# A change to a kernel

A Trainium2 kernel in raw Bass. Each change is traced through the code before it is run; then its result is given, and at the end why.

## The inputs

From the reference program:

~~~python
kernel_name = 'mk_flamingo_gated_d1_seqx_r2_3f8e64'
~~~

The reference program's inputs, by name, type and shape:

~~~text
x: float32 [16, 512, 512]
ctx_1024: float32 [16, 512, 512]
g_xattn: float32 [1]
g_ffn: float32 [1]
L0_xattn_w_q: float32 [512, 512]
L0_xattn_b_q: float32 [512]
L0_xattn_w_k: float32 [512, 512]
L0_xattn_b_k: float32 [512]
L0_xattn_w_v: float32 [512, 512]
L0_xattn_b_v: float32 [512]
L0_xattn_w_o: float32 [512, 512]
L0_xattn_b_o: float32 [512]
L0_ffn_gate_w: float32 [8, 512]
L0_ffn_w1: float32 [8, 512, 1024]
L0_ffn_w2: float32 [8, 1024, 512]
L0_ffn_w3: float32 [8, 512, 1024]
~~~

## The kernel

This version passes the check below. Parts that the changes do not touch are left out, as marked.

~~~python
from contextlib import ExitStack
import concourse.bass as bass
from concourse import mybir
F32 = mybir.dt.float32
F32R = mybir.dt.float32r
BF16 = mybir.dt.bfloat16
I32 = mybir.dt.int32
U32 = mybir.dt.uint32
ALU = mybir.AluOpType
ACT = mybir.ActivationFunctionType
AX_X = mybir.AxisListType.X
P = 128
EPS = 1e-5
RW = 528
TILE = 256
HEADS = 16
def project_qkv(nc, x, ctx_t, wq_t, wk_t, wv_t, bq, bk, ident_dram, q_parts, k_parts, v_raw):
    B, S, D = x.shape
    KT = D // P
    MT = D // P
    TT = S // P
    HD = q_parts.shape[3]
    GH = P // HD
    SENT = 2 * GH * 16
    with ExitStack() as ctx:
        def sb(name, shape, dt=F32):
            return ctx.enter_context(nc.sbuf_tensor(name, shape, dt))
        def sem(name):
            return ctx.enter_context(nc.semaphore(name))
        w_raw = sb("w_raw", [P, 3, KT, D])
        w_hi = sb("w_hi", [P, 3, KT, D], F32R)
        w_lo = sb("w_lo", [P, 3, KT, D], F32R)
        WQ, WK, WV = range(3)
        bias = sb("bias", [P, 2, MT])
        ident = sb("ident_a", [P, P])
# ... lines 36 to 44 left out
        var_eps = sb("var_eps", [P, TT])
        rstd = sb("rstd", [P, TT])
        neg_half = sb("neg_half", [P, TT])
        ctx_raw = sb("ctx_raw", [P, KT, S])
        ctx_hi = sb("ctx_hi", [P, KT, S], F32R)
        ctx_lo = sb("ctx_lo", [P, KT, S], F32R)
        xn_hi = sb("xn_hi", [P, KT, S], F32R)
        xn_lo = sb("xn_lo", [P, KT, S], F32R)
        kst_hi = sb("kst_hi", [P, MT, S], F32R)
        kst_lo = sb("kst_lo", [P, MT, S], F32R)
        qst_hi = sb("qst_hi", [P, MT, S], F32R)
        qst_lo = sb("qst_lo", [P, MT, S], F32R)
# ... lines 57 to 63 stand in the diff
        x_loaded = sem("x_loaded")
        ctx_loaded = sem("ctx_loaded")
        stats_ready = sem("stats_ready")
        halves_ready = sem("halves_ready")
        moments_ready = sem("moments_ready")
        var_eps_ready = sem("var_eps_ready")
        rstd_ready = sem("rstd_ready")
        xn_ready = sem("xn_ready")
        ctx_hi_ready = sem("ctx_hi_ready")
        ctx_lo_ready = sem("ctx_lo_ready")
        turned = sem("turned")
        xn_hi_ready = sem("xn_hi_ready")
        xn_lo_ready = sem("xn_lo_ready")
        projected = sem("projected")
        hi_out = sem("hi_out")
        lo_out = sem("lo_out")
        v_out = sem("v_out")
        k_stored = sem("k_stored")
        q_stored = sem("q_stored")
        v_stored = sem("v_stored")
# ... lines 84 to 96 stand in the diff
                for g in range(GH):
                    sp.dma_start(heads[g, part], tile[g * HD:g * HD + HD].bitcast(F32)).then_inc(stored, 16)
            def batch(b, last):
                if not last:
# ... lines 101 to 107 stand in the diff
                store_heads(k_parts, b, 1, kst_lo, k_stored)
                sp.wait_ge(v_out, TT * b + TT)
                sp.dma_start(v_raw[b].rearrange("(t p) d -> p t d", p=P), vst[:]).then_inc(v_stored, 16)
                sp.wait_ge(hi_out, 2 * MT * b + 2 * MT)
# ... lines 112 to 118 stand in the diff
            sp.wait_ge(k_stored, SENT * B + SENT)
            sp.wait_ge(q_stored, SENT * B + SENT)
            sp.wait_ge(v_stored, 16 * B + 16)
        @block.gpsimd
        def _(pool):
            pool.memset(neg_half[:], -0.5).then_inc(pow_const_ready, 1)
            pool.wait_ge(pow_const_ready, 1)
            with pool.Fori(0, B) as b:
                pool.wait_ge(var_eps_ready, b + 1)
# ... lines 128 to 135 stand in the diff
            act.sem_inc(v_stored, 16)
            def split_ctx(b):
                act.wait_ge(ctx_loaded, 16 * b + 16)
                act.activation(ctx_hi[:], ctx_raw[:], ACT.Copy).then_inc(ctx_hi_ready, 1)
            def batch(b, last):
                act.wait_ge(k_stored, SENT * b + SENT)
                for m in range(MT):
                    act.wait_ge(projected, 3 * MT * b + m + 1)
                    act.activation(kst_hi[:, m], proj[:, m], ACT.Identity, bias=bias[:, 1, m:m + 1]).then_inc(hi_out, 1)
                for k in range(KT):
                    act.wait_ge(turned, KT * b + k + 1)
                    act.activation(xn_hi[:, k], turn[:, k], ACT.Copy).then_inc(xn_hi_ready, 1)
                if not last:
                    act.wait_ge(projected, 3 * MT * b + 2 * MT)
                    split_ctx(b + 1)
                act.wait_ge(q_stored, SENT * b + SENT)
# ... lines 152 to 165 stand in the diff
                dve.tensor_tensor(ctx_lo[:], ctx_raw[:], ctx_hi[:].bitcast(F32), ALU.subtract).then_inc(ctx_lo_ready, 1)
            def norm(b):
                dve.wait_ge(x_loaded, 16 * b + 16)
                for t in range(TT):
                    dve.bn_stats(stats[:, t], x_tok[:, t]).then_inc(stats_ready, 1)
                dve.wait_ge(stats_ready, TT * b + TT)
                even, odd = stats[:, :, 0:3], stats[:, :, 3:6]
                dve.tensor_tensor(mean_sum[:], even[:, :, 1], odd[:, :, 1], ALU.add).then_inc(halves_ready, 1)
                dve.tensor_tensor(mean_gap[:], even[:, :, 1], odd[:, :, 1], ALU.subtract).then_inc(halves_ready, 1)
                dve.tensor_tensor(square_sum[:], even[:, :, 2], odd[:, :, 2], ALU.add).then_inc(halves_ready, 1)
                dve.wait_ge(halves_ready, 3 * b + 3)
                dve.tensor_scalar(mean[:], mean_sum[:], 0.5, None, ALU.mult).then_inc(moments_ready, 1)
# ... lines 178 to 187 left out
            def batch(b, last):
                dve.wait_ge(k_stored, SENT * b + SENT)
                for m in range(MT):
                    dve.wait_ge(hi_out, 2 * MT * b + m + 1)
                    lo_part(kst_lo[:, m], proj[:, m], bias[:, 1, m:m + 1], kst_hi[:, m])
                for k in range(KT):
                    dve.wait_ge(xn_hi_ready, KT * b + k + 1)
                    dve.tensor_tensor(xn_lo[:, k], turn[:, k], xn_hi[:, k].bitcast(F32), ALU.subtract).then_inc(xn_lo_ready, 1)
                dve.wait_ge(v_stored, 16 * b + 16)
                for t in range(TT):
                    dve.wait_ge(projected, 3 * MT * b + MT + t + 1)
                    dve.tensor_copy(vst[:, t], proj[:, t]).then_inc(v_out, 1)
                if not last:
                    split_ctx(b + 1)
                    norm(b + 1)
                dve.wait_ge(q_stored, SENT * b + SENT)
# ... lines 204 to 211 stand in the diff
        @block.tensor
        def _(pe):
            def product(out, left, right):
                for k in range(KT):
                    (lh, ll), (rh, rl) = left(k), right(k)
                    pe.matmul(out, lh, rh, start=(k == 0), stop=False)
                    pe.matmul(out, ll, rh, start=False, stop=False)
                    last = pe.matmul(out, lh, rl, start=False, stop=(k == KT - 1))
# ... lines 220 to 237 stand in the diff
                            lambda k: (w_hi[:, WV, k], w_lo[:, WV, k]))
                pe.wait_ge(xn_lo_ready, KT * b + KT)
                for m in range(MT):
                    pe.wait_ge(v_out, TT * b + m + 1)
                    product(proj[:, m], weight(WQ, m), lambda k: (xn_hi[:, k], xn_lo[:, k]))
            batch(0)
            with pe.Fori(1, B) as b:
                batch(b)
def attend_and_route(nc, x, q_parts, k_parts, v_raw, wo_t, bv, bo, gates, gate_w_t, consts, x1_rows, rows, counts,
                     heads=HEADS):
    B, S, D = x.shape
    H = heads
    HD = D // H
    SCALE = HD ** -0.5
    KB = S // P
    TT = S // P
    KT = D // P
    GH = P // HD
    NG = H // GH
    E = gate_w_t.shape[1]
    VW = 3 * HD
    DVE_LO = (3,)
    SK = 3 * HD
    HALF = H // 2
    with ExitStack() as ctx:
        def sb(name, shape, dt=F32):
            return ctx.enter_context(nc.sbuf_tensor(name, shape, dt))
        def sem(name):
            return ctx.enter_context(nc.semaphore(name))
# ... lines 267 to 271 left out
        ident = cst[:, 0:P]
# ... lines 273 to 284 left out
        kst = sb("kst", [P, H, S], F32R)
        v_in = sb("v_in", [P, KB, HALF * HD])
        v_sb = [sb(f"v_{i}", [P, KB, HALF * VW + P - VW], F32R) for i in range(2)]
        m_cols = sb("m_cols", [P, 2, KB])
        p_full = sb("p_full", [P, KB, S])
        p_hi = sb("p_hi", [P, KB, S], F32R)
        p_lo = sb("p_lo", [P, KB, S], F32R)
# ... lines 292 to 323 left out
        const_ready = sem("const_ready")
        bias_ps_ready = sem("bias_ps_ready")
# ... lines 326 to 365 left out
        const_set = sem("const_set")
        gate_ready = sem("gate_ready")
        bias_ready = sem("bias_ready")
# ... lines 369 to 373 left out
        def at_least(eng, semaphore, value):
            if not (isinstance(value, int) and value <= 0):
                eng.wait_ge(semaphore, value)
        def f32(ap):
            return ap.bitcast(F32)
        def head_exists(b, h):
            if isinstance(b, int):
                return 0 <= H * b + h < H * B
            return True
        def past_first(b):
            return not isinstance(b, int) or b >= 2
        def wait_lo(eng, w, kb):
            if kb in DVE_LO:
                eng.wait_ge(p_lo_dve, len(DVE_LO) * w + DVE_LO.index(kb) + 1)
            else:
                others = [k for k in range(KB) if k not in DVE_LO]
                eng.wait_ge(p_lo_pool, len(others) * w + others.index(kb) + 1)
        def make_lo(eng, w, kb):
            eng.wait_ge(exp_done, KB * w + kb + 1)
            eng.tensor_tensor(p_lo[:, kb, :], p_full[:, kb, :], f32(p_hi[:, kb, :]), ALU.subtract).then_inc(
                p_lo_dve if kb in DVE_LO else p_lo_pool, 1)
        def v_part(i, part):
            return v_sb[i][:, :, 0:HALF * VW].rearrange("p k (h c) -> p k h c", c=VW)[:, :, :, part * HD:part * HD + HD]
        def group_exists(b, n):
            return not isinstance(b, int) or 0 <= NG * b + n < NG * B
        PROJECT_AT = [divmod(27 + 4 * t + g, KB) for t in range(TT) for g in range(NG)]
        RESIDUAL_AT = [divmod(31 + 4 * t, KB) for t in range(TT)]
        MOMENTS_AT, *NORM_AT = [divmod(44 + n, KB) for n in range(3)]
        TURN_AT = [divmod(48 + 2 * k, KB) for k in range(KT)]
        X2T_AT = [divmod(49 + 2 * k, KB) for k in range(KT)]
        LOGITS_AT = [divmod(55 + k, KB) for k in range(KT)]
        TAKE_LOGITS_AT, TURN_LOGITS_AT, SCORES_AT, EXP_AT, MASK_AT = [divmod(59 + n, KB) for n in range(5)]
        RANK_AT, SLOTS_AT = (0, 3), (1, 1)
        block = ctx.enter_context(nc.Block())
        def run(eng, slot):
# ... lines 409 to 411 left out
            with eng.Fori(2, B) as b:
# ... lines 413 to 419 left out
        def _(sp):
            for dst, src in ((wo_raw[:], wo_t.rearrange("(k p) n -> p k n", p=P)),
                             (gw[:], gate_w_t.rearrange("(k p) e -> p k e", p=P)),
                             (cst[:], consts), (gate_raw[:], gates), (bv_sb[:], bv), (bo_sb[:], bo)):
                sp.dma_start(dst, src).then_inc(const_loaded, 16)
            def load_stacks(b, h):
                q_h, k_h = [parts[b, h:h + 2].rearrange("h c r s -> (c r) h s") for parts in (q_parts, k_parts)]
                hs = slice(h, h + 2)
                for dst, src in ((qst[0:2 * HD, hs, :], q_h), (qst[2 * HD:SK, hs, :], q_h[0:HD]),
                                 (kst[0:HD, hs, :], k_h[0:HD]), (kst[HD:SK, hs, :], k_h)):
                    sp.dma_start(f32(dst), src).then_inc(stack_loaded[h // GH], 16)
            def load_v(b, i):
                src = v_raw[b].rearrange("(k p) d -> p k d", p=P)[:, :, i * HALF * HD:(i + 1) * HALF * HD]
                sp.dma_start(v_in[:], src).then_inc(v_loaded, 16)
# ... lines 434 to 436 left out
            sp.wait_ge(const_set, 1)
            sp.dma_start(x1_rows[B * S:B * S + 2 * P, :].rearrange("(p j) d -> p (j d)", j=2), zero_rows.rearrange("p j d -> p (j d)")).then_inc(pads_stored, 16)
            def slot(b, h, prefetch=True):
                first, tail = isinstance(b, int) and b == 0, isinstance(b, int) and b >= B
                u, c = H * b + h, b - 1
                if h == 0 and not first:
                    if isinstance(b, int) and b == 1:
# ... lines 444 to 448 left out
                def stack_head():
                    z, j = u - 4, (h - 4) % GH
                    if j == 0:
                        at_least(sp, o_summed, NG * b + h // GH - 1)
                        sp.sem_inc(group_begun, 1)
                    sp.wait_ge(o_staged, z + 1)
                    for part, dst in enumerate((o_by_hi[:], o_by_lo[:], sums[:, (h // GH + 1) % 2, :])):
                        sp.dma_start(dst[HD * j:HD * j + HD, :], staged[HD * part:HD * part + HD, h % 2, :]).then_inc(stacked[h % 2], 16)
# ... lines 457 to 460 left out
                if not first and not tail and h in (0, 2):
                    sp.wait_ge(st_done, KB * (u - 2))
                    load_stacks(b, H + h - 4)
                if h >= 4 and h % 2 == 0 and not tail and prefetch:
                    sp.wait_ge(st_done, KB * (u - 2))
# ... lines 466 to 469 left out
                if h == 12 and not first:
                    sp.wait_ge(xn2_ready, TT * b)
                    sp.dma_start(x1_rows[bass.ds(c * S, S), :].rearrange("(t p) d -> p t d", p=P), x1[:]).then_inc(x1_stored, 16)
# ... lines 473 to 480 left out
                    slot(b, h)
            for h in range(H):
                slot(B - 1, h, prefetch=False)
            for h in range(H):
                slot(B, h)
            sp.wait_ge(slots_ready, B)
            sp.dma_start(counts, carry[0:1, :]).then_inc(counts_stored, 16)
            sp.wait_ge(counts_stored, 16)
            sp.wait_ge(pads_stored, 16)
            sp.wait_ge(x1_stored, 16 * B)
            sp.wait_ge(rows_stored, 2 * TT * 16 * B)
        @block.gpsimd
        def _(pool):
# ... lines 494 to 499 stand in the diff
                G = NG * b + h // GH - 2
                for kb in range(KB):
                    if group_exists(b, h // GH - 2):
                        if h % GH == 0 and kb == 0:
                            pool.wait_ge(stacked[0], 96 * (G + 1))
                            pool.wait_ge(stacked[1], 96 * (G + 1))
                            at_least(pool, ot_lo_ready, G)
                            pool.tensor_tensor(o_t[:], o_by_hi[:], o_by_lo[:], ALU.add).then_inc(o_summed, 1)
                        if h % GH == 1 and kb == 3:
                            pool.wait_ge(recip_done, KB * (G + 1))
                            pool.wait_ge(o_summed, G + 1)
                            pool.tensor_tensor(o_t[:], o_t[:], recip[:], ALU.mult).then_inc(o_norm_ready, 1)
# ... lines 512 to 520 left out
                if 2 <= h < 2 + 2 * TT and past_first(b):
                    send_rows(b - 2, h - 2)
            def send_rows(c, n):
                if n == 0:
                    pool.wait_ge(slots_ready, c + 1)
                    pool.sem_inc(rows_sent, 1)
                pool.indirect_dma_start(rows, bass.IndirectOffsetOnAxis(slot_u[:, n // TT, n % TT:n % TT + 1], 0),
                                        xr[:, n % TT, :], None).then_inc(rows_stored, 16)
            run(pool, slot)
            for n in range(2 * TT):
                send_rows(B - 1, n)
        @block.scalar
        def _(act):
# ... lines 534 to 540 stand in the diff
                for kb in range(KB):
                    if head_exists(b, h - 2):
                        w = u - 2
                        act.wait_ge(st_done, KB * w + kb + 1)
                        act.activation(p_full[:, kb, :], st_ps[:, kb % 2, :], ACT.Exp, scale=SCALE)
                        act.activation(p_hi[:, kb, :], st_ps[:, kb % 2, :], ACT.Exp, scale=SCALE).then_inc(exp_done, 1)
                    if kb == 1:
                        if h in (1, 5) and not tail:
                            i = h // 4
                            act.wait_ge(v_loaded, 16 * (2 * b + i + 1))
                            at_least(act, p_used, KB * (H * b - HALF * (1 - i)))
                            act.activation(v_part(i, 0), v_in[:].rearrange("p k (h c) -> p k h c", c=HD), ACT.Copy).then_inc(v_hi_ready, 1)
                    if kb == 3 and h % GH == 2 and group_exists(b, h // GH - 2):
# ... lines 554 to 562 left out
                if head_exists(b, h - 3):
                    y = u - 3
                    act.wait_ge(p_used, KB * (y + 1))
                    at_least(act, stacked[(h - 3) % 2], 48 * ((H * b + h - 3) // 2) if isinstance(b, int) else b * (48 * H // 2) + 48 * ((h - 3) // 2))
                    act.activation(staged[:, (h - 3) % 2, :], pv_ps[0:VW, (h - 3) % 2, :], ACT.Copy).then_inc(o_staged, 1)
            def x2t_copy(b, k):
                act.wait_ge(xn2_turned, KT * (b - 1) + k + 1)
                act.activation(x2t[:, k, :], work_ps[:], ACT.Copy).then_inc(x2t_ready, 1)
            run(act, slot)
        @block.vector
        def _(dve):
            dve.wait_ge(gate_ready, 2)
            dve.wait_ge(const_loaded, 96)
            dve.tensor_tensor(wo_lo[:], wo_raw[:], f32(wo_hi[:]), ALU.subtract).then_inc(bias_ps_ready, 1)
# ... lines 577 to 590 stand in the diff
                dve.tensor_scalar(bv_wide[:, k, :], ones_f[:], bv_sb[:, k:k + 1], None, ALU.mult).then_inc(bias_ps_ready, 1)
            dve.wait_ge(gated, 1)
            dve.tensor_copy(bias_rows[0:HD, :], work_ps[0:HD, :]).then_inc(bias_ready, 1)
            dve.wait_ge(bias_ready, 1)
            dve.tensor_tensor(bias_rows[HD:2 * HD, :], work_ps[0:HD, :], f32(bias_rows[0:HD, :]), ALU.subtract).then_inc(bias_ready, 1)
            LN_STEPS = 6
            RT_STEPS = 26
            def slot(b, h):
                first, tail = isinstance(b, int) and b == 0, isinstance(b, int) and b >= B
                u, c = H * b + h, b - 1
                for kb in range(KB):
                    if not tail:
                        dve.wait_ge(smax_done, KB * u + kb + 1)
# ... lines 604 to 606 left out
                    if kb == 1 and head_exists(b, h - 1):
                        dve.wait_ge(m_turned, u)
                        maxima = turn_ps[0:KB, 0:P].unsqueeze(1).to_broadcast([KB, KB, P])
                        own = cst[0:KB, 0:KB].unsqueeze(2).to_broadcast([KB, KB, P])
                        rows_m = qst[SK:SK + KB, (h - 1) % H, :].rearrange("r (c q) -> r c q", q=P)
# ... lines 612 to 616 left out
                    if h % GH in (0, 1) and kb in (0, 2) and group_exists(b, h // GH - 2):
# ... lines 618 to 623 left out
                        blk = slice(part * P, part * P + P)
                        dve.reciprocal(recip[:, blk], sums[:, (h // GH) % 2, blk]).then_inc(recip_done, 1)
                    if (kb - 1) % KB in DVE_LO and head_exists(b, h - 2 - (kb == 0)):
                        make_lo(dve, H * b + h - 2 - (kb == 0), (kb - 1) % KB)
# ... lines 628 to 722 left out
                ranks = work_ps[:, 0:TT * E].rearrange("p (t e) -> p t e", e=E)
                spread = carry[:].unsqueeze(1).to_broadcast([P, TT, E])
                step(dve.tensor_tensor(rt[:, 11], ranks, spread, ALU.add)); done()
                step(dve.tensor_tensor(carry[:], carry[:], work_ps[:, TT * E:TT * E + E], ALU.add))
                step(dve.tensor_tensor(rt[:, 3], rt[:, 11], rt[:, 5], ALU.mult))
                step(dve.tensor_tensor(rt[:, 4], rt[:, 11], rt[:, 9], ALU.mult)); done()
                step(dve.tensor_reduce(r4[:, 7], rt[:, 3], AX_X, ALU.add))
                step(dve.tensor_reduce(r4[:, 8], rt[:, 4], AX_X, ALU.add)); done()
                step(dve.tensor_copy(slot_u[:, 0], r4[:, 7])); done()
                dve.tensor_copy(slot_u[:, 1], r4[:, 8]).then_inc(slots_ready, 1)
                assert n[0] == RT_STEPS, n
            run(dve, slot)
# ... lines 735 to 745 stand in the diff
                for kb in range(KB):
                    blk = slice(kb * P, kb * P + P)
                    if not tail:
                        if kb == 0 and h % GH == 0:
                            pe.wait_ge(stack_loaded[h // GH], 32 * GH * b + 32 * GH)
                        at_least(pe, max_done, KB * u + kb - 1)
                        pe.matmul(smax_ps[:, kb % 2, :], qst[0:SK, h, blk], kst[0:SK, h, :], start=True, stop=True).then_inc(smax_done, 1)
                    if head_exists(b, h - 3):
                        hy, y = (h - 3) % H, u - 3
                        half, hv = hy // HALF, hy % HALF
                        if kb == 0:
                            if hy == 0:
# ... lines 758 to 762 left out
                        v_head = v_sb[half][:, kb, hv * VW:hv * VW + P]
                        pe.matmul(pv_ps[:, hy % 2, :], v_head, p_hi[:, kb, :], start=(kb == 0), stop=False)
                        last = pe.matmul(pv_ps[:, hy % 2, :], v_head, p_lo[:, kb, :], start=False, stop=(kb == KB - 1))
                        last.then_inc(p_used, 1)
                    if head_exists(b, h - 2):
# ... lines 768 to 770 left out
                        at_least(pe, exp_done, KB * w + kb - 1)
                        pe.matmul(st_ps[:, kb % 2, :], kst[0:SK + KB, hw, blk], qst[0:SK + KB, hw, :], start=True, stop=True).then_inc(st_done, 1)
                    if kb == 1 and head_exists(b, h - 1):
                        pe.wait_ge(max_done, KB * u)
                        at_least(pe, m_row_ready, u - 1)
                        pe.transpose(turn_ps[0:KB, 0:P], m_cols[:, (h - 1) % 2, :], ident).then_inc(m_turned, 1)
                    if not first:
                        if (h, kb) in PROJECT_AT:
                            n = PROJECT_AT.index((h, kb))
                            out_projection(b, n // NG, n % NG)
                        if (h, kb) in TURN_AT:
                            turn_x2(b, TURN_AT.index((h, kb)))
                        if (h, kb) in LOGITS_AT:
                            gate_logits(b, LOGITS_AT.index((h, kb)))
                        if (h, kb) == TURN_LOGITS_AT:
                            turn_logits(b)
                    if (h, kb) == RANK_AT and past_first(b):
# ... lines 788 to 793 stand in the diff
                if t == 0:
                    pe.wait_ge(ot_lo_ready, NG * (b - 1) + g + 1)
                tok = slice(t * P, t * P + P)
                if g == 0:
                    pe.matmul(work_ps[:], row_pick[:], bias_rows[:], start=True, stop=False)
                pe.matmul(work_ps[:], ot_hi[:, g, tok], wo_hi[:, g, :], start=False, stop=False)
                pe.matmul(work_ps[:], ot_lo[:, g, tok], wo_hi[:, g, :], start=False, stop=False)
                last = pe.matmul(work_ps[:], ot_hi[:, g, tok], wo_lo[:, g, :], start=False, stop=(g == NG - 1))
                if g == NG - 1:
                    last.then_inc(o_projected, 1)
            def turn_x2(b, k):
                if k == 0:
# ... lines 806 to 808 left out
                for t in range(TT):
                    last = pe.transpose(work_ps[:, t * P:t * P + P], xr[:, t, k * P:k * P + P], ident)
# ... lines 811 to 834 left out
def run_experts(nc, rows, counts, w1, w3, w2, ident_dram, first_row, pad_ids, out_rows):
    E, D, HID = w1.shape
    CAP = rows.shape[0] // E
    TB = TILE // P
    KT = D // P
    MB = HID // P
    RING = 4
    CH = 4
    MAX_TILES = (CAP - TILE) // TILE
    ALL_TILES = E * MAX_TILES
    with ExitStack() as ctx:
        def sb(name, shape, dt=F32):
            return ctx.enter_context(nc.sbuf_tensor(name, shape, dt))
        def sem(name):
            return ctx.enter_context(nc.semaphore(name))
        def f32(ap):
            return ap.bitcast(F32)
        up_raw = sb("up_raw", [P, 2, KT, HID])
        up_hi = sb("up_hi", [P, 2, KT, HID], F32R)
        up_lo = sb("up_lo", [P, 2, KT, HID], F32R)
        down_raw = sb("down_raw", [P, MB, D])
        down_hi = sb("down_hi", [P, MB, D], F32R)
        down_lo = sb("down_lo", [P, MB, D], F32R)
        ident = sb("ident_m", [P, P])
# ... lines 859 to 861 left out
        xt_hi = sb("xt_hi", [P, KT, TILE], F32R)
        xt_lo = sb("xt_lo", [P, KT, TILE], F32R)
        gated_half = sb("gated_half", [P, 2, TILE])
        h_raw = sb("h_raw", [P, MB, TILE])
        h_hi = sb("h_hi", [P, MB, TILE], F32R)
        h_lo = sb("h_lo", [P, MB, TILE], F32R)
        y = sb("y", [P, TB, D])
        counts_f = sb("counts_f", [1, E])
        first_row_sb = sb("first_row_sb", [1, E])
        pad_ids_sb = sb("pad_ids_sb", [P, TB, 2])
        count_step = sb("count_step", [1, 2, E])
        row_end = sb("row_end", [1, E], I32)
        tiles_i = sb("tiles_i", [1, 2, E], I32)
        tiles = sb("tiles", [1, E], I32)
        pad = sb("pad", [P, TB, RW])
        up_ps = ctx.enter_context(nc.psum_tensor("up_ps", [P, RING, 2, TILE], F32))
        turn_ps = ctx.enter_context(nc.psum_tensor("turn_m_ps", [P, KT, TILE], F32))
        down_ps = ctx.enter_context(nc.psum_tensor("down_ps", [P, TB, D], F32))
        setup_loaded = sem("setup_loaded")
# ... lines 881 to 887 stand in the diff
        down_lo_ready = sem("down_lo_ready")
        xg_loaded = sem("xg_loaded")
        id_loaded = sem("id_loaded")
        turned = sem("turned_m")
        xt_hi_ready = sem("xt_hi_ready")
        xt_lo_ready = sem("xt_lo_ready")
        up_done = sem("up_done")
        raw_free = sem("raw_free")
        silu_ready = sem("silu_ready")
        h_made = sem("h_made")
        h_hi_ready = sem("h_hi_ready")
        h_lo_ready = sem("h_lo_ready")
# ... lines 900 to 904 left out
        UP_PARTS = 2 * CH
        block = ctx.enter_context(nc.Block())
        def tile_loops(eng, body, expert=None, peel_last=False):
            r = eng.alloc_register("tiles_before")
            eng.reg_mov(r, 0)
            def one(e):
                if expert:
                    expert(e, eng.snap(r, min_val=0, max_val=ALL_TILES))
                before = eng.snap(r, min_val=0, max_val=ALL_TILES)
                n = eng.value_load(tiles[0:1, bass.ds(e, 1)], min_val=1, max_val=MAX_TILES)
                with eng.Fori(0, n) as i:
                    body(e, i, before + i)
                eng.reg_add(r, r, n)
            with eng.Fori(0, E - 1 if peel_last else E) as e:
                one(e)
            if peel_last:
# ... lines 921 to 952 stand in the diff
                for t in range(TB):
                    pool.wait_ge(y_made, f * TB + (TB + t + 1))
                    pool.sem_inc(y_seen, 1)
                    pool.indirect_dma_start(out_rows, bass.IndirectOffsetOnAxis(id_u[:, t:t + 1], 0), y[:, t, :], None,
                                            compute_op=ALU.add).then_inc(scattered, 16)
                pool.wait_ge(scattered, f * 32 + 32)
                pool.sem_inc(y_sent, 1)
            def expert(e, f):
                for c in range(CH):
                    ms = slice(c * MB // CH, (c + 1) * MB // CH)
                    pool.wait_ge(down_hi_ready, e * CH + (c + 1))
                    pool.tensor_tensor(down_lo[:, ms, :], down_raw[:, ms, :], f32(down_hi[:, ms, :]), ALU.subtract).then_inc(down_lo_ready, 1)
                if not isinstance(e, int):
                    pool.wait_ge(up_lo_ready, e * UP_PARTS + UP_PARTS)
                    pool.sem_inc(raw_free, 1)
                    pool.wait_ge(down_lo_ready, e * CH + CH)
                    pool.sem_inc(raw_free, 1)
                    load_weights(pool, e + 1)
            tile_loops(pool, tile, expert, peel_last=True)
        @block.scalar
        def _(act):
            act.wait_ge(count_steps, 7)
            def turn_hi(f):
                for j in range(2):
# ... lines 977 to 990 stand in the diff
            def tile(e, i, f):
                def hi(m):
                    act.wait_ge(h_made, f * MB + (RING + m + 1))
                    if m == 0:
                        act.wait_ge(down_done, f * TB + TB)
                    act.activation(h_hi[:, m, :], h_raw[:, m, :], ACT.Copy).then_inc(h_hi_ready, 1)
                for m in range(MB):
                    act.wait_ge(up_done, f * MB + (m + 1))
                    act.wait_ge(h_made, f * MB + (RING + m - 1))
                    act.activation(gated_half[:, m % 2, :], up_ps[:, m % RING, 0, :], ACT.Silu).then_inc(silu_ready, 1)
                    if m:
                        hi(m - 1)
# ... lines 1003 to 1005 left out
            tile_loops(act, tile, expert)
        @block.vector
        def _(dve):
            dve.sem_inc(h_made, RING)
            dve.wait_ge(setup_loaded, 64)
            dve.tensor_tensor(count_step[:, 0], counts_f[:], first_row_sb[:], ALU.subtract).then_inc(count_steps, 1)
            dve.tensor_copy(row_end[:], counts_f[:]).then_inc(count_steps, 1)
            dve.wait_ge(pad_zeroed, 1)
            pairs = pad[:, :, D:D + 2 * E].rearrange("p t (e c) -> p t e c", c=2)
            dve.tensor_copy(pairs[:, :, :, 0], pad_ids_sb[:, :, 0].unsqueeze(2).to_broadcast([P, TB, E])).then_inc(count_steps, 1)
            dve.wait_ge(count_steps, 3)
            dve.tensor_scalar(count_step[:, 1], count_step[:, 0], float(TILE - 1), None, ALU.add).then_inc(count_steps, 1)
# ... lines 1018 to 1020 left out
            dve.tensor_scalar(tiles_i[:, 1], tiles_i[:, 0], TILE.bit_length() - 1, None, ALU.arith_shift_right).then_inc(count_steps, 1)
# ... lines 1022 to 1029 left out
            def expert(e, f):
                W = HID // CH
                for c in range(CH):
                    for i in range(2):
                        cols = slice(c * W, c * W + W)
                        dve.wait_ge(up_hi_ready, e * UP_PARTS + (2 * c + i + 1))
                        dve.tensor_tensor(up_lo[:, i, :, cols], up_raw[:, i, :, cols], f32(up_hi[:, i, :, cols]), ALU.subtract).then_inc(up_lo_ready, 1)
# ... lines 1037 to 1058 left out
            weigh_before(tile_loops(dve, tile, expert))
        @block.tensor
        def _(pe):
            pe.sem_inc(turned, 2)
            pe.sem_inc(down_done, TB)
            pe.wait_ge(count_steps, 7)
            pe.wait_ge(setup_loaded, 64)
            def turn(f):
                pe.wait_ge(xg_loaded, f * 16 + 16)
                for k in range(KT):
                    for t in range(TB):
                        last = pe.transpose(turn_ps[:, k, t * P:t * P + P], xg[:, t, k * P:k * P + P], ident[:])
                    if k % 2:
                        last.then_inc(turned, 1)
            def tile(e, i, f):
                pe.wait_ge(xt_lo_ready, f * 2 + 2)
                for m in range(MB):
                    if m % (MB // CH) == 0:
                        pe.wait_ge(up_lo_ready, e * UP_PARTS + (2 * (m * CH // MB) + 2))
                    pe.wait_ge(h_made, f * MB + (m + 1))
                    cols = slice(m * P, m * P + P)
                    for w in range(2):
                        out = up_ps[:, m % RING, w, :]
                        for k in range(KT):
                            pe.matmul(out, up_hi[:, w, k, cols], xt_hi[:, k, :], start=(k == 0), stop=False)
                            pe.matmul(out, up_lo[:, w, k, cols], xt_hi[:, k, :], start=False, stop=False)
                            last = pe.matmul(out, up_hi[:, w, k, cols], xt_lo[:, k, :], start=False, stop=(k == KT - 1))
                    last.then_inc(up_done, 1)
                turn(f + 1)
                for t in range(TB):
                    pe.wait_ge(y_made, f * TB + (t + 1))
                    tok = slice(t * P, t * P + P)
                    for m in range(MB):
                        if t == 0:
                            if m % (MB // CH) == 0:
                                pe.wait_ge(down_lo_ready, e * CH + (m * CH // MB + 1))
# ... lines 1095 to 1100 left out
            tile_loops(pe, tile)
def build(nc, x, ctx_t, wq_t, wk_t, wv_t, wo_t, bq, bk, bv, bo, gates, gate_w_t, w1, w3, w2, ident, consts, first_row, pad_ids, out_rows):
    B, S, D = x.shape
    E = w1.shape[0]
    capacity = B * S + TILE
    q_parts, k_parts = [nc.dram_tensor(n, [B, HEADS, 2, D // HEADS, S], F32).ap() for n in ("q_parts", "k_parts")]
    v_raw = nc.dram_tensor("v_raw", [B, S, D], F32).ap()
    rows = nc.dram_tensor("rows", [E * capacity, RW], F32).ap()
    counts = nc.dram_tensor("counts", [1, E], F32).ap()
    project_qkv(nc, x, ctx_t, wq_t, wk_t, wv_t, bq, bk, ident, q_parts, k_parts, v_raw)
    attend_and_route(nc, x, q_parts, k_parts, v_raw, wo_t, bv, bo, gates, gate_w_t, consts, out_rows, rows, counts)
    run_experts(nc, rows, counts, w1, w3, w2, ident, first_row, pad_ids, out_rows)
def kernel(x, ctx_1024, g_xattn, g_ffn, L0_xattn_w_q, L0_xattn_b_q, L0_xattn_w_k, L0_xattn_b_k, L0_xattn_w_v,
# ... lines 1114 to 1117 left out
    B, S, D = x.shape
    E = L0_ffn_w1.shape[0]
    TT = S // P
    capacity = B * S + TILE
# ... lines 1122 to 1133 left out
    arrays = dict(
        x=x, ctx_t=np.asarray(ctx_1024).transpose(0, 2, 1),
        wq_t=np.asarray(L0_xattn_w_q).T, wk_t=np.asarray(L0_xattn_w_k).T, wv_t=np.asarray(L0_xattn_w_v).T,
        wo_t=np.asarray(L0_xattn_w_o).T,
        bq=columns(L0_xattn_b_q), bk=columns(L0_xattn_b_k), bv=columns(L0_xattn_b_v),
        bo=np.asarray(L0_xattn_b_o)[None, :],
        gates=np.broadcast_to(np.concatenate([np.asarray(g_xattn), np.asarray(g_ffn)])[None, :], (P, 2)),
        gate_w_t=np.asarray(L0_ffn_gate_w).T, w1=L0_ffn_w1, w3=L0_ffn_w3, w2=L0_ffn_w2,
        ident=eye, consts=consts, first_row=first_row,
        pad_ids=np.stack([B * S + token[:, 0:TILE // P], np.zeros((P, TILE // P), np.float32)], axis=2),
# ... lines 1144 to 1150 left out
    out = nc.dram_tensor("out_0_dram", (B * S + TILE, D), F32, kind="ExternalOutput").ap()
# ... lines 1152 to 1154 left out
~~~

## The check

Each version is built for the chip and then run in the instruction-level simulator with its race detector on. The run must end, and the outputs must be finite and agree with the reference within bounds. A version can fail by a data race, a semaphore race, a deadlock, NaN or inf, wrong values, a read of memory that it has not written, or a refusal by the build. The simulator fills memory that was never written with NaN and refuses most reads of bytes that still belong to an earlier tile.

## Change 1, to the kernel above

~~~diff
--- before.py
+++ after.py
@@ -57,7 +57,8 @@
         vst = sb("vst", [P, TT, D])
         proj = ctx.enter_context(nc.psum_tensor("proj", [P, 4, S], F32))
         turn = ctx.enter_context(nc.psum_tensor("turn", [P, KT, S], F32))
-        w_loaded = sem("w_loaded")
+        w_loaded = [sem(f"w_loaded_{n}") for n in "qkv"]
+        small_loaded = sem("small_loaded")
         w_hi_ready = sem("w_hi_ready")
         w_lo_ready = sem("w_lo_ready")
         pow_const_ready = sem("pow_const_ready")
@@ -84,13 +85,12 @@
         block = ctx.enter_context(nc.Block())
         @block.sync
         def _(sp):
-            for i, w in enumerate((wq_t, wk_t, wv_t)):
-                sp.dma_start(w_raw[:, i], w.rearrange("(k p) n -> p k n", p=P)).then_inc(w_loaded, 16)
-            sp.dma_start(bias[:, 0], bq).then_inc(w_loaded, 16)
-            sp.dma_start(bias[:, 1], bk).then_inc(w_loaded, 16)
-            sp.dma_start(ident[:], ident_dram).then_inc(w_loaded, 16)
-            def load(b):
+            def load_weight(i):
+                w = (wq_t, wk_t, wv_t)[i]
+                sp.dma_start(w_raw[:, i], w.rearrange("(k p) n -> p k n", p=P)).then_inc(w_loaded[i], 16)
+            def load_ctx(b):
                 sp.dma_start(ctx_raw[:], ctx_t[b].rearrange("(k p) s -> p k s", p=P)).then_inc(ctx_loaded, 16)
+            def load_x(b):
                 sp.dma_start(x_tok[:], x[b].rearrange("(t p) d -> p t d", p=P)).then_inc(x_loaded, 16)
             def store_heads(parts, b, part, tile, stored):
                 heads = parts[b].rearrange("(m g) c r s -> g c r m s", g=GH)
@@ -101,7 +101,8 @@
                     sp.wait_ge(ctx_hi_ready, b + 1)
                     sp.wait_ge(ctx_lo_ready, b + 1)
                     sp.wait_ge(xn_ready, TT * b + TT)
-                    load(b + 1)
+                    load_ctx(b + 1)
+                    load_x(b + 1)
                 sp.wait_ge(hi_out, 2 * MT * b + MT)
                 store_heads(k_parts, b, 0, kst_hi, k_stored)
                 sp.wait_ge(lo_out, 2 * MT * b + MT)
@@ -112,7 +113,13 @@
                 store_heads(q_parts, b, 0, qst_hi, q_stored)
                 sp.wait_ge(lo_out, 2 * MT * b + 2 * MT)
                 store_heads(q_parts, b, 1, qst_lo, q_stored)
-            load(0)
+            load_weight(WK)
+            load_ctx(0)
+            for dst, src in ((bias[:, 0], bq), (bias[:, 1], bk), (ident[:], ident_dram)):
+                sp.dma_start(dst, src).then_inc(small_loaded, 16)
+            load_x(0)
+            load_weight(WV)
+            load_weight(WQ)
             with sp.Fori(0, B - 1) as b:
                 batch(b, False)
             batch(B - 1, True)
@@ -128,8 +135,8 @@
                 pool.tensor_tensor(rstd[:], var_eps[:], neg_half[:], ALU.pow).then_inc(rstd_ready, 1)
         @block.scalar
         def _(act):
-            act.wait_ge(w_loaded, 96)
-            for i in range(3):
+            def split_weight(i):
+                act.wait_ge(w_loaded[i], 16)
                 act.activation(w_hi[:, i], w_raw[:, i], ACT.Copy).then_inc(w_hi_ready, 1)
             act.sem_inc(k_stored, SENT)
             act.sem_inc(q_stored, SENT)
@@ -152,14 +159,18 @@
                 for m in range(MT):
                     act.wait_ge(projected, 3 * MT * b + 2 * MT + m + 1)
                     act.activation(qst_hi[:, m], proj[:, m], ACT.Identity, bias=bias[:, 0, m:m + 1]).then_inc(hi_out, 1)
+            split_weight(WK)
             split_ctx(0)
+            act.wait_ge(small_loaded, 48)
+            split_weight(WV)
+            split_weight(WQ)
             with act.Fori(0, B - 1) as b:
                 batch(b, False)
             batch(B - 1, True)
         @block.vector
         def _(dve):
-            for i in range(3):
-                dve.wait_ge(w_hi_ready, i + 1)
+            def split_weight(n, i):
+                dve.wait_ge(w_hi_ready, n + 1)
                 dve.tensor_tensor(w_lo[:, i], w_raw[:, i], w_hi[:, i].bitcast(F32), ALU.subtract).then_inc(w_lo_ready, 1)
             def split_ctx(b):
                 dve.wait_ge(ctx_hi_ready, b + 1)
@@ -204,8 +215,12 @@
                 for m in range(MT):
                     dve.wait_ge(hi_out, 2 * MT * b + MT + m + 1)
                     lo_part(qst_lo[:, m], proj[:, m], bias[:, 0, m:m + 1], qst_hi[:, m])
+            split_weight(0, WK)
             split_ctx(0)
+            dve.wait_ge(small_loaded, 48)
             norm(0)
+            split_weight(1, WV)
+            split_weight(2, WQ)
             with dve.Fori(0, B - 1) as b:
                 batch(b, False)
             batch(B - 1, True)
@@ -220,18 +235,23 @@
                 last.then_inc(projected, 1)
             def weight(i, m):
                 return lambda k: (w_hi[:, i, k, m * P:m * P + P], w_lo[:, i, k, m * P:m * P + P])
-            pe.wait_ge(w_lo_ready, 3)
             def batch(b):
                 pe.wait_ge(ctx_lo_ready, b + 1)
+                if isinstance(b, int):
+                    pe.wait_ge(w_lo_ready, 1)
                 for m in range(MT):
                     if not isinstance(b, int) or b > 0:
                         pe.wait_ge(lo_out, 2 * MT * b - MT + m + 1)
                     product(proj[:, m], weight(WK, m), lambda k: (ctx_hi[:, k], ctx_lo[:, k]))
+                if isinstance(b, int):
+                    pe.wait_ge(small_loaded, 48)
                 pe.wait_ge(xn_ready, TT * b + TT)
                 for k in range(KT):
                     for t in range(TT):
                         last = pe.transpose(turn[:, k, t * P:t * P + P], xn[:, t, k * P:k * P + P], ident[:])
                     last.then_inc(turned, 1)
+                if isinstance(b, int):
+                    pe.wait_ge(w_lo_ready, 3)
                 for t in range(TT):
                     pe.wait_ge(lo_out, 2 * MT * b + t + 1)
                     product(proj[:, t], lambda k, t=t: (ctx_hi[:, k, t * P:t * P + P], ctx_lo[:, k, t * P:t * P + P]),
@@ -494,6 +514,12 @@
             pool.memset(neg_half[:], -0.5).then_inc(const_ready, 1)
             pool.memset(zero_rows, 0.0).then_inc(const_set, 1)
             pool.wait_ge(const_ready, 1)
+            pool.wait_ge(const_set, 1)
+            pool.memset(f32(kst[SK:SK + KB, :, :]), 1.0).then_inc(const_ready, 1)
+            pool.wait_ge(const_ready, 2)
+            for i in range(2):
+                pool.memset(f32(v_sb[i][:]), 1.0).then_inc(const_ready, 1)
+            pool.wait_ge(const_ready, 4)
             def slot(b, h):
                 first, tail = isinstance(b, int) and b == 0, isinstance(b, int) and b >= B
                 c = b - 1
@@ -534,7 +560,7 @@
             act.wait_ge(const_loaded, 96)
             act.activation(wo_hi[:], wo_raw[:], ACT.Copy).then_inc(gate_ready, 1)
             act.activation(gate[:], gate_raw[:], ACT.Tanh).then_inc(gate_ready, 1)
-            act.wait_ge(bias_ps_ready, 9)
+            act.wait_ge(const_ready, 4)
             def slot(b, h):
                 first, tail = isinstance(b, int) and b == 0, isinstance(b, int) and b >= B
                 u, c = H * b + h, b - 1
@@ -577,14 +603,11 @@
             dve.tensor_copy(tri[:], tri_f).then_inc(bias_ps_ready, 1)
             dve.memset(ones_bf[:], 1.0).then_inc(bias_ps_ready, 1)
             dve.memset(ones_f[:], 1.0).then_inc(bias_ps_ready, 1)
-            dve.memset(f32(kst[SK:SK + KB, :, :]), 1.0).then_inc(bias_ps_ready, 1)
-            for i in range(2):
-                dve.memset(f32(v_sb[i][:]), 1.0).then_inc(bias_ps_ready, 1)
             dve.tensor_copy(tok_id[:], cst[:, 2 * P + TT * E:2 * P + TT * E + TT]).then_inc(bias_ps_ready, 1)
             dve.tensor_copy(carry[:], cst[:, 2 * P + TT * E + TT:2 * P + TT * E + TT + E]).then_inc(bias_ps_ready, 1)
             dve.memset(f32(bias_rows[:]), 0.0).then_inc(bias_ps_ready, 1)
             dve.memset(f32(row_pick[:]), 0.0).then_inc(bias_ps_ready, 1)
-            dve.wait_ge(bias_ps_ready, 11)
+            dve.wait_ge(bias_ps_ready, 8)
             for row in (0, HD):
                 dve.memset(f32(row_pick[row:row + 1, :]), 1.0).then_inc(bias_ps_ready, 1)
             for k in range(KT):
@@ -735,11 +758,11 @@
         @block.tensor
         def _(pe):
             pe.wait_ge(const_loaded, 96)
-            pe.wait_ge(bias_ps_ready, 13 + KT)
+            pe.wait_ge(bias_ps_ready, 10 + KT)
             for k in range(KT):
                 pe.matmul(work_ps[:], bv_wide[:, k, :], wo_raw[:, k, :], start=(k == 0), stop=False)
             pe.matmul(work_ps[:], ones_f[0:1, :], bo_sb[:], start=False, stop=True).then_inc(gated, 1)
-            pe.wait_ge(bias_ready, 2)
+            pe.wait_ge(const_ready, 4)
             def slot(b, h):
                 first, tail = isinstance(b, int) and b == 0, isinstance(b, int) and b >= B
                 u, c = H * b + h, b - 1
@@ -788,6 +811,8 @@
                         rank(b - 1)
             def out_projection(b, t, g):
                 if g == 0 and t == 0:
+                    if isinstance(b, int) and b == 1:
+                        pe.wait_ge(bias_ready, 2)
                     at_least(pe, slots_ready, b - 1)
                 elif g == 0:
                     pe.wait_ge(x1_ready, TT * (b - 1) + t)
@@ -881,7 +906,9 @@
         count_steps = sem("count_steps")
         pad_zeroed = sem("pad_zeroed")
         pads_written = sem("pads_written")
-        weights_loaded = sem("weights_loaded")
+        pads_seen = sem("pads_seen")
+        up_loaded = [sem(f"up_loaded_{n}") for n in range(2)]
+        down_loaded = sem("down_loaded")
         up_hi_ready = sem("up_hi_ready")
         up_lo_ready = sem("up_lo_ready")
         down_hi_ready = sem("down_hi_ready")
@@ -921,32 +948,35 @@
                 one(E - 1)
             return eng.snap(r, min_val=1, max_val=ALL_TILES)
         def load_weights(eng, e):
-            for i, w in enumerate((w1, w3)):
-                eng.dma_start(up_raw[:, i], w[e].rearrange("(k p) n -> p k n", p=P)).then_inc(weights_loaded, 16)
-            eng.dma_start(down_raw[:], w2[e].rearrange("(m p) n -> p m n", p=P)).then_inc(weights_loaded, 16)
+            for n in range(2):
+                cols = slice(n * HID // 2, (n + 1) * HID // 2)
+                for i, w in enumerate((w1, w3)):
+                    eng.dma_start(up_raw[:, i, :, cols], w[e].rearrange("(k p) n -> p k n", p=P)[:, :, cols]).then_inc(up_loaded[n], 16)
+            eng.dma_start(down_raw[:], w2[e].rearrange("(m p) n -> p m n", p=P)).then_inc(down_loaded, 16)
         @block.sync
         def _(sp):
             for dst, src in ((counts_f, counts), (first_row_sb, first_row), (pad_ids_sb, pad_ids), (ident, ident_dram)):
                 sp.dma_start(dst[:], src).then_inc(setup_loaded, 16)
             sp.dma_start(id_weight[:], pad_ids).then_inc(id_loaded, 16)
             sp.wait_ge(count_steps, 7)
-            for e in range(E):
-                end = sp.value_load(row_end[0:1, e:e + 1], min_val=e * CAP, max_val=(e + 1) * CAP - TILE)
+            def expert(e, f):
+                end = sp.value_load(row_end[0:1, bass.ds(e, 1)], min_val=0, max_val=E * CAP - TILE)
                 sp.dma_start(rows[bass.ds(end, TILE), :].rearrange("(t p) d -> p t d", p=P), pad[:]).then_inc(pads_written, 16)
-            sp.wait_ge(pads_written, 16 * E)
+                sp.wait_ge(pads_written, e * 16 + 16)
+                sp.sem_inc(pads_seen, 1)
             def tile(e, i, f):
                 start = e * CAP + i * TILE
                 sp.wait_ge(turned, f * 2 + 2)
                 sp.dma_start(xg[:], rows[bass.ds(start, TILE), 0:D].rearrange("(t p) d -> p t d", p=P)).then_inc(xg_loaded, 16)
                 sp.wait_ge(y_made, f * TB + TB)
                 sp.dma_start(id_weight[:], rows[bass.ds(start, TILE), bass.ds(e * 2 + D, 2)].rearrange("(t p) c -> p t c", p=P)).then_inc(id_loaded, 16)
-            total = tile_loops(sp, tile)
+            total = tile_loops(sp, tile, expert)
             sp.wait_ge(turned, total * 2 + 2)
             sp.dma_start(xg[:], rows[0:TILE, 0:D].rearrange("(t p) d -> p t d", p=P)).then_inc(xg_loaded, 16)
         @block.gpsimd
         def _(pool):
+            pool.memset(pad[:], 0.0).then_inc(pad_zeroed, 1)
             load_weights(pool, 0)
-            pool.memset(pad[:], 0.0).then_inc(pad_zeroed, 1)
             pool.sem_inc(y_sent, 2)
             pool.wait_ge(count_steps, 7)
             def tile(e, i, f):
@@ -977,14 +1007,16 @@
                     act.wait_ge(turned, f * 2 + (2 + j + 1))
                     act.activation(xt_hi[:, 2 * j:2 * j + 2, :], turn_ps[:, 2 * j:2 * j + 2, :], ACT.Copy).then_inc(xt_hi_ready, 1)
             def expert(e, f):
-                act.wait_ge(weights_loaded, e * 48 + 48)
                 act.wait_ge(turned, f * 2 + 4)
                 W = HID // CH
                 for c in range(CH):
+                    if c % (CH // 2) == 0:
+                        act.wait_ge(up_loaded[c // (CH // 2)], e * 32 + 32)
                     for i in range(2):
                         cols = slice(c * W, c * W + W)
                         act.activation(up_hi[:, i, :, cols], up_raw[:, i, :, cols], ACT.Copy).then_inc(up_hi_ready, 1)
                 act.wait_ge(down_done, f * TB + TB)
+                act.wait_ge(down_loaded, e * 16 + 16)
                 for c in range(CH):
                     ms = slice(c * MB // CH, (c + 1) * MB // CH)
                     act.activation(down_hi[:, ms, :], down_raw[:, ms, :], ACT.Copy).then_inc(down_hi_ready, 1)
~~~

### Trace

1. Hunks in order.
- QKV semaphores: `w_loaded` becomes three, `small_loaded` is new.
- QKV sync queue: load order is now K weight, context, small tensors, x, V weight, Q weight.
- Scalar, vector and tensor queues there: `w_raw`, `w_hi` and `w_lo` are split K, V, Q, with waits spread out.
- Attention gpsimd: 1.0 memsets of `kst` rows and both `v_sb` move here from vector, on `const_ready` 2 to 4.
- Scalar and tensor: starting waits become `const_ready` 4; counts on `bias_ps_ready` fall by 3; `bias_ready` moves into `out_projection`.
- Experts: `weights_loaded` becomes `up_loaded[0..1]` and `down_loaded`; `up_raw` loads go by column halves.
- Pads are written once per expert inside the loop; the `pad` memset precedes the weight loads.

2. QKV weight counts. Scalar runs `split_weight(WK)`, then `WV`, then `WQ`, so `w_hi_ready` reads 1, 2, 3 for K, V, Q. Vector calls `split_weight(0, WK)`, `(1, WV)`, `(2, WQ)` and waits for 1, 2, 3. Does the position get mixed with the index (WQ=0, WK=1, WV=2)? The first argument sets the wait and the second picks the slice, so the pairs match. Each `w_loaded[i]` receives one DMA of 16 and is waited at 16, the full completion count in the Trainium skill's page on DMA.

3. Tensor queue, batch 0. K products read `w_hi/w_lo[:, WK]` after `w_lo_ready` 1, which is K's, and `ctx_lo_ready` 1, which follows `ctx_hi_ready` 1. Transposes read `ident` after `small_loaded` 48 (three DMAs of 16) and `xn` after `xn_ready` TT. V and Q products follow `w_lo_ready` 3. For b=1 and the last b the `isinstance` waits are absent, but the same queue has passed them in batch 0. Nothing rewrites the weights.

4. Who reads `bias` before it lands? Scalar reads it in `batch(0)` behind its own `small_loaded` 48. Vector's `lo_part` reads it in `batch(0)` behind its own wait too. `norm(0)` uses x and pool's result, and none of the visible lines needs `bias`.

5. Cycle test for the opening. Sync issues every load without a wait. Scalar K needs only the K weight; `split_ctx(0)` needs context. Vector K follows scalar K, its context part follows scalar's. `norm(0)` needs `x_loaded` 16 and pool's power. Tensor K needs both vector results. Scalar `batch(0)` waits on `projected` 1, reachable. No loop closes.

6. Attention, counting `bias_ps_ready`: `wo_lo` 1, `tri` 2, `ones_bf` 3, `ones_f` 4, `tok_id` 5, `carry` 6, `bias_rows` 7, `row_pick` 8. The wait for 8 covers the `row_pick` memset before rows 0 and HD are rewritten. These two give 10 and the `bv_wide` loop 10+KT, exactly the tensor wait. The old count, with three more memsets, was 11 and 13+KT, consistent.

7. `const_ready` in pool: `neg_half` 1, `kst` 2, `v_sb` 3 and 4. Readers: tensor's `kst[0:SK + KB, ...]` in the score product and `v_head` ones follow `const_ready` 4. Writers: scalar's `v_part(i, 0)` follows `const_ready` 4, so the memset of 1.0 cannot land over it. Consumers of `v_hi_ready` come behind that. Sync loads `kst[0:96]` without a wait, while the memset covers partitions 96 to 99: disjoint. Both memsets target SBUF, which gpsimd can write.

8. Does `zero_rows` share bytes with `kst` or `v_sb`, so that the pad DMA reads ones? Its definition is left out. Before the change vector's memsets of those tensors had no order with pool's memset of `zero_rows`, so an overlap would have been a race there. The new `const_set` wait adds no hazard.

9. Scalar lost its `bias_ps_ready` 9. Its printed slot work reads `st_ps`, `v_in`, `pv_ps`, `work_ps`, each under its own semaphore. Writes of `p_full` and `p_hi` wait for `st_done`, which tensor gives only after its bias matmuls, so even the setup operands have been consumed by then.

10. Tensor lost `bias_ready` 2 before slot 0. Could it overwrite `work_ps` while vector copies it into `bias_rows`? In b=0 the `if not first` guard skips projection, turns and logits; rank needs `past_first`, b≥2. Slot work uses `smax_ps`, `st_ps`, `pv_ps`, `turn_ps`. The first `work_ps` write is `PROJECT_AT[0]` = divmod(27, 4) = (6, 3) in b=1, index 0, t=0, g=0, and that call waits `bias_ready` 2 before both the write and the read of `bias_rows`. Sync's own `b == 1` test shows that b=1 comes as an int, and the dynamic loop begins at 2. Later calls inherit the wait by queue order.

11. Bank sharing with `work_ps`: `smax_ps`, `st_ps` and `pv_ps` are indexed by two slots of 512 fp32, a bank each, making six; `turn_ps` and `work_ps` are the other two separate tensors. The Trainium skill's PSUM page asks for no two engines on one bank and quadrant; vector reads only `work_ps` here. That closes the collision question.

12. Expert weights. With CH=4, chunks 0 and 1 cover columns 0 to HID/2, chunks 2 and 3 the rest, matching waits on `up_loaded[0]` at c=0 and `[1]` at c=2. Each gets two DMAs, 32 per expert: e=0 waits 32, e=1 waits 64. Can next expert's increments meet this wait? Pool loads e+1 only after `up_lo_ready` 8(e+1), which needs all `up_hi_ready`, hence both scalar waits. `down_loaded` 16(e+1) is likewise behind `down_lo_ready` CH(e+1). The raw buffers are free by the same waits. `peel_last=True` skips the load after the last expert.

13. Pads. Sync passes `count_steps` 7 first, which includes the vector writes into `pad` after `pad_zeroed`. For e=0 the DMA goes to `rows[end...]`, the wait is 16; e=1 waits 32; the last waits 16E. Tile loads of e follow on the same queue after that completion. Expert e-1's reads still in flight stay below (e-1)·CAP + B·S, under e·CAP, so the pad of e does not touch them. The final `rows[0:TILE]` read follows all pads. `end` is bounded by E·CAP-TILE, so the slice stays inside. Each pad increment follows the previous wait on sync, so `pads_written` is not ambiguous; `pads_seen` has no waiter.

14. Could the loop stall? Tensor's `turn(f+1)` across an expert boundary needs sync's next `xg` load, now also delayed by a self-completing pad DMA. `id_loaded` order is unchanged. `value_load` with `bass.ds(e, 1)` has the form used on `tiles` in `tile_loops`, on a [1, E] I32 tensor.

15. Forecast: no fault found. The riskiest access is tensor's first `work_ps` write after the moved wait, closed by `pe.wait_ge(bias_ready, 2)` at b=1, t=0, g=0; next is the `v_sb` memset, closed by `act.wait_ge(const_ready, 4)`. A residual risk lies in left-out definitions.

Verdict before the run: it passes the check (chance of passing: 88 in 100).

### Result

The version passed the check.

## Why change 1 passed

A near version failed with a data race:

~~~text
RaceCondition: Serialization hazard (Pool instruction with Q7 core 6 writing SBUF partitions 96-111 then Pool instruction with Q7 core 0 writing SBUF partitions 96-111): the earlier instruction is Pool instruction #39 and engine Pool is only synchronized with Pool instructions through #37 when the current instruction issues; two Q7 cores both reading, or both writing, the same 16 SBUF partitions at the same time can corrupt data and hang the Pool engine (seen on trn2 hardware). Make the Pool engine wait for the earlier instruction's completion before it issues the current one.
Earlier instruction:
[cut]
~~~

From that version to this one:

~~~diff
--- before.py
+++ after.py
@@ -514,5 +514,8 @@
             pool.memset(neg_half[:], -0.5).then_inc(const_ready, 1)
             pool.memset(zero_rows, 0.0).then_inc(const_set, 1)
+            pool.wait_ge(const_ready, 1)
+            pool.wait_ge(const_set, 1)
             pool.memset(f32(kst[SK:SK + KB, :, :]), 1.0).then_inc(const_ready, 1)
+            pool.wait_ge(const_ready, 2)
             for i in range(2):
                 pool.memset(f32(v_sb[i][:]), 1.0).then_inc(const_ready, 1)
~~~

The place most easily broken is the start of the attention gpsimd queue, where this change moves the 1.0 memsets from vector. Recounting RW = 528 as D + 2E, as the expert code uses it, gives D = 512, so HD = 32 and SK = 96. Thus `kst[SK:SK + KB]` starts at partition 96. By the settled Pool rule, the cores count from the operand's start, so core 0 writes 96-111 there. In a memset starting at 0, core 6 writes those partitions.

The near version issued `neg_half`, `zero_rows` and `kst` with no wait between them. The message names core 6, then core 0, on 96-111. Pool is synchronized through #37 only, and the earlier instruction is #39, likely the `zero_rows` memset. Here `pool.wait_ge(const_ready, 1)` and `pool.wait_ge(const_set, 1)` precede the `kst` memset. `pool.wait_ge(const_ready, 2)` separates it from the `v_sb` memsets, which meet the same partitions in the opposite core order. Removing only that last wait was not run.

The deciding rule comes from the message. The Trainium skill's GPSIMD page agrees that consecutive Pool instructions are no barrier between cores and that a wait on the completion semaphore is. In the earlier passing kernel the `kst` memset ran on vector, so no Q7 core pair met there.

On a chip. No chip run of this version is shown, and a pass in the simulator leaves that open.

The trace in hindsight. The forecast was right. Steps 6 and 10 settled the recounted semaphores and the moved `bias_ready` wait, but the nearest danger went unexamined. Step 7 tested the Pool memsets only against other engines. Step 8 gave the `const_set` wait no role beyond adding no hazard, though it holds core 0 back from core 6. Steps 8 and 11 rested on left-out declarations of `zero_rows` and the PSUM tensors. The pass settles, for the simulator, the doubts about byte overlap, bank sharing and the per-expert pad stores.

To carry over. When memsets move to gpsimd, compare the start partitions of neighbouring Pool instructions: where different Q7 cores would touch the same 16 partitions, look for a wait on the earlier one's completion, even if the tensors are disjoint.
